# A change to a kernel

A Trainium2 kernel in raw Bass. Each change is traced through the code before it is run; then its result is given, and at the end why.

## The inputs

From the reference program:

~~~python
kernel_name = 'mk_audio_tower_d1_tok_audfeat512_r4_428c8b'
~~~

The reference program's inputs, by name, type and shape:

~~~text
x: float32 [16, 512, 128]
L0_tok_W0: float32 [128, 1024]
L0_tok_b0: float32 [128]
L0_tok_pos0: float32 [1, 127, 128]
L0_tok_W1: float32 [128, 2048]
L0_tok_b1: float32 [128]
L0_tok_pos1: float32 [1, 63, 128]
L0_tok_W2: float32 [128, 4096]
L0_tok_b2: float32 [128]
L0_tok_pos2: float32 [1, 31, 128]
L0_tok_scale_emb: float32 [3, 128]
L0_attn_w_qkv: float32 [384, 128]
L0_attn_w_agg: float32 [128, 128]
L0_attn_b_agg: float32 [128]
L0_ffn_expert_weights: float32 [1024, 2]
L0_ffn_expert_indices: int32 [1024, 2]
L0_ffn_w1: float32 [8, 128, 512]
L0_ffn_w2: float32 [8, 512, 128]
~~~

## The kernel

This version passes the check below. Parts that the changes do not touch are left out, as marked.

~~~python
from contextlib import ExitStack
import concourse.bass as bass
from concourse import mybir
F32 = mybir.dt.float32
F32R = mybir.dt.float32r
I32 = mybir.dt.int32
U32 = mybir.dt.uint32
ALU = mybir.AluOpType
ACT = mybir.ActivationFunctionType
AX_X = mybir.AxisListType.X
P = 128
BATCH, CTX = 16, 512
PATCHES = (8, 16, 32)
N_SCALE = tuple((CTX - p) // (p // 2) + 1 for p in PATCHES)
N_AT = (0, N_SCALE[0], N_SCALE[0] + N_SCALE[1])
N = sum(N_SCALE)
N0, N1 = P, N - P
TILE_N = (N0, N1)
NE = N + 1
TAPS = sum(PATCHES)
TAP_AT = (0, PATCHES[0], PATCHES[0] + PATCHES[1])
GROUP = 8
GROUPS = BATCH // GROUP
# ... lines 24 to 29 stand in the diff
FFN_B = -(-T_FFN // N)
FJ = 2 * FFN_B
COLS = FJ * TOP_K
def ffn_rows(b, t):
    return max(0, min(TILE_N[t], T_FFN - N * b - P * t))
# ... lines 35 to 42 stand in the diff
assert TILES_BEFORE[-1] == N_TILES
WT_PARTS = ((0, 4), (4, 8), (8, 16), (16, 24), (24, 32), (32, 40), (40, 48), (48, 56))
X_SUBS = (1, 1)
X_PARTS = tuple((g, 0, 128 * m, 128 * m + 128) for g in range(GROUPS) for m in range(4))
UNITS = tuple(u for g in range(GROUPS) for u in (
# ... lines 48 to 62 stand in the diff
def steps_of(u):
    scale, g, pieces = UNITS[u]
    return [(u, k, i, c) for i in range(len(pieces)) for k in range(3) for c in range(PATCHES[scale])]
LEFT = [s for u in range(FIRST, len(UNITS)) for s in steps_of(u)]
def unit_ends():
# ... lines 68 to 74 stand in the diff
                    ends[(c, half)] = s[0]
            at += much
    assert at == len(LEFT), (at, len(LEFT))
# ... lines 78 to 82 left out
def w_parts_for(scale):
    return 1 + max(n for n, (lo, hi) in enumerate(WT_PARTS) if lo < TAP_AT[scale] + PATCHES[scale])
def x_parts_for(scale, g, piece):
    first, n, b0, nb = piece
    end = (first + n - 1) * (PATCHES[scale] // 2) + PATCHES[scale]
    size = GROUP // X_SUBS[g]
    subs = range(b0 // size, (b0 + nb - 1) // size + 1)
    return 1 + max(m for m, (gg, sub, lo, hi) in enumerate(X_PARTS) if gg == g and sub in subs and lo < end)
def build(nc, x0, x1, wt, pos, bias, wqkv, wagg, bagg, consts, ew, ei, w1, w2, out):
    with ExitStack() as ctx:
        def sb(name, shape, dt=F32):
            return ctx.enter_context(nc.sbuf_tensor(name, shape, dt))
        def sem(name):
            return ctx.enter_context(nc.semaphore(name))
        x_of = (x0, x1)
        bias_sb = sb("bias_sb", [P, 6])
        comb = sb("comb", [P, N])
        wqkv_sb = sb("wqkv_sb", [P, 5, P])
        wagg_sb = sb("wagg_sb", [P, P])
        bagg_sb = sb("bagg_sb", [P, P])
        c_sb = sb("c_sb", [P, C_END])
# ... lines 104 to 126 left out
        o_sb = sb("o_sb", [P, 2, P])
        o_T = sb("o_T", [P, N])
# ... lines 129 to 139 stand in the diff
        lt_t = sb("lt_t", [P, EXPERTS, EXPERTS])
        base_e = sb("base_e", [P, EXPERTS])
        end_e = sb("end_e", [P, EXPERTS])
        base_s = sb("base_s", [P, EXPERTS])
        slot_f = sb("slot_f", [P, COLS])
        slot_u = sb("slot_u", [P, COLS], U32)
# ... lines 146 to 159 stand in the diff
                nc.sbuf_tensor("x_hi1", x_shape(1), F32R) as x_hi1, \
                nc.sbuf_tensor("w_raw", [P, TAPS, P], F32) as w_raw, \
                nc.sbuf_tensor("w_hi", [P, TAPS, P], F32R) as w_hi:
            pass
        with nc.sbuf_tensor("x_lo0", x_shape(0), F32R) as x_lo0, \
                nc.sbuf_tensor("x_gap0", x_shape(0), F32), \
                nc.sbuf_tensor("x_lo1", x_shape(1), F32R) as x_lo1, \
# ... lines 167 to 169 left out
        x_raw, x_hi, x_lo = (x_raw0, x_raw1), (x_hi0, x_hi1), (x_lo0, x_lo1)
        w1_sb = sb("w1_sb", [P, EXPERTS, FFN])
# ... lines 172 to 190 stand in the diff
        zero_set, z_cleared = sem("zero_set"), sem("z_cleared")
        pads_set, psum_set = sem("pads_set"), sem("psum_set")
        consts_r = sem("consts_r")
        comb_ready = sem("comb_ready")
        w_hi_ready, w_lo_ready = sem("w_hi_ready"), sem("w_lo_ready")
        x_hi_ready, x_lo_ready = sem("x_hi_ready"), sem("x_lo_ready")
        tok_done, hT_ready = sem("tok_done"), sem("hT_ready")
        h_turned, h_ready = sem("h_turned"), sem("h_ready")
        stats_ready, mv_ready = sem("stats_ready"), sem("mv_ready")
        eps_added, rstd_ready, hb_ready = sem("eps_added"), sem("rstd_ready"), sem("hb_ready")
        z_ready, z_turned, zT_ready = sem("z_ready"), sem("z_turned"), sem("zT_ready")
        q_done, k_done, v_done = sem("q_done"), sem("k_done"), sem("v_done")
        q_hi_ready, q_ready = sem("q_hi_ready"), sem("q_ready")
        k_hi_ready, k_ready, v_ready = sem("k_hi_ready"), sem("k_ready"), sem("v_ready")
        s1_done, max_ready = sem("s1_done"), sem("max_ready")
        max_placed, nmaxT_ready = sem("max_placed"), sem("nmaxT_ready")
        s2_done, probs_ready = sem("s2_done"), sem("probs_ready")
        pv_done, o_raw_ready, o_turned = sem("pv_done"), sem("o_raw_ready"), sem("o_turned")
        rden_ready, o_ready, on_turned, oT_ready = (
            sem("rden_ready"), sem("o_ready"), sem("on_turned"), sem("oT_ready"))
# ... lines 211 to 224 stand in the diff
        def _(sp):
            def load_wt(n):
                lo, hi = WT_PARTS[n]
# ... lines 228 to 245 stand in the diff
            load_wt(1)
            load_x(2)
# ... lines 248 to 271 stand in the diff
            def store_h1(b):
# ... lines 273 to 287 stand in the diff
                    for i in range(2):
                        sp.wait_ge(scattered[i], 16 * TOP_K * len([b for b, t in FFN_TILES if b % 2 == i]))
                    sp.wait_ge(tok_done, len(UNITS))
# ... lines 291 to 303 stand in the diff
                    store_h1(c - 1)
            sp.wait_ge(final_out, 32)
            for i in range(2):
                sp.wait_ge(stored[i], 32 * len([b for b in range(FFN_B, BATCH) if b % 2 == i]))
        @block.gpsimd
# ... lines 309 to 323 stand in the diff
                pool.wait_ge(mv_ready, b * 2 + 2)
                g.tensor_tensor(var_eps[:], mv[:, :, 1], eps_t[:], ALU.add).then_inc(eps_added, 1)
# ... lines 326 to 330 left out
                g.tensor_tensor(hb[:, b % 4], h_sb[:], bagg_sb[:].unsqueeze(1).to_broadcast([P, 2, P]),
                                ALU.add).then_inc(hb_ready, 1)
            def ffn_rstd(b):
                pool.wait_ge(mv2_ready, 2 * b + 2)
                g.tensor_tensor(var_eps2[:], mv2[:, :, 1], eps_t[:], ALU.add).then_inc(eps2_added, 1)
                pool.wait_ge(eps2_added, b + 1)
                g.tensor_tensor(rstd2[:], var_eps2[:], mhalf_t[:], ALU.pow).then_inc(rstd2_ready, 1)
            def scatter(b):
                pool.wait_ge(z2_ready, 2 * b + 2)
# ... lines 340 to 358 stand in the diff
                for i in range(lo, min(hi, ROUND_TILES[n])):
                    e = pool.value_load(te_i[0:1, TILES_BEFORE[n] + i:TILES_BEFORE[n] + i + 1],
                                        min_val=0, max_val=EXPERTS - 1)
                    if n:
                        pool.wait_ge(hid_done, TILES_BEFORE[n - 1] + i + 1)
                    g.tensor_copy(w1_now[:, i, :],
                                  w1_sb[:, bass.ds(e, 1), :].rearrange("p a f -> p (a f)")).then_inc(w1_ready, 1)
            for c in range(-2, BATCH):
                if 0 <= c - 2 < FFN_B:
                    scatter(c - 2)
# ... lines 369 to 385 stand in the diff
            def h_copy(b):
                act.wait_ge(h_turned, b + 1)
# ... lines 388 to 390 left out
                s.copy(h_sb[:], m_ps[:, 1, 0:2 * P].rearrange("p (t d) -> p t d", t=2)).then_inc(h_ready, 1)
            def zT_copy(b):
                act.wait_ge(z_turned, b + 1)
                s.copy(zT[:], m_ps[:, 2, 0:N]).then_inc(zT_ready, 1)
# ... lines 395 to 418 left out
            def gelu(n, i):
                if not (0 <= n < ROUNDS and i < ROUND_TILES[n]):
                    return
                act.wait_ge(hid_done, TILES_BEFORE[n] + i + 1)
# ... lines 423 to 426 left out
            def hi_w(n):
                lo, hi = WT_PARTS[n]
                act.wait_ge(wt_in[n], 16)
                s.copy(w_hi[:, lo:hi], w_raw[:, lo:hi]).then_inc(w_hi_ready, 1)
# ... lines 431 to 437 stand in the diff
            hi_w(1)
            hi_x(2)
            hi_x(3)
            hi_w(2)
            hi_w(3)
            hi_w(4)
# ... lines 444 to 449 stand in the diff
            hi_x(7)
            act.wait_ge(consts_in, 16)
# ... lines 452 to 482 left out
        def _(dve):
            v = nc.vector
            v.memset(m_ps[:], 0.0).then_inc(psum_set, 1)
            def hT_evac(u):
                scale, g, pieces = UNITS[u]
                bank = s_ps[:, u] if u < FIRST else e_ps
                dve.wait_ge(tok_done, u + 1)
                at = 0
                for i, (first, n, b0, nb) in enumerate(pieces):
                    a = UNIT_AT[scale] + first
                    size = GROUP // X_SUBS[g]
                    subs = max(1, nb // size)
                    ps = bank[:, at:at + n * nb].rearrange("p (s n b) -> p s b n", s=subs, n=n)
                    at += n * nb
                    ins = v.tensor_tensor(
                        hT[:, g, b0:b0 + nb, a:a + n].rearrange("p (s b) n -> p s b n", s=subs), ps,
                        comb[:, a:a + n].unsqueeze(1).unsqueeze(1).to_broadcast([P, subs, nb // subs, n]),
                        ALU.add)
                ins.then_inc(hT_ready, 1)
            def lo_w(n):
                lo, hi = WT_PARTS[n]
                dve.wait_ge(w_hi_ready, n + 1)
                v.tensor_tensor(w_lo[:, lo:hi], w_raw[:, lo:hi], w_hi[:, lo:hi].bitcast(F32),
                                ALU.subtract).then_inc(w_lo_ready, 1)
# ... lines 507 to 514 stand in the diff
                ins.then_inc(route, 1)
                dve.wait_ge(route, steps[0])
            def prepare_consts():
# ... lines 518 to 523 stand in the diff
                    v.tensor_scalar(cs, cs, bias_sb[:, i:i + 1], bias_sb[:, 3 + i:4 + i], ALU.add,
                                    ALU.add).then_inc(comb_ready, 1)
                for a in ahead:
# ... lines 527 to 557 stand in the diff
                                ALU.is_le)
                link(v.tensor_tensor(rank[:], rank[:], onehot[:], ALU.mult))
                v.tensor_reduce(te_f[:], te_t[:], AX_X, ALU.add)
                link(v.tensor_reduce(slot_f[:], rank[:], AX_X, ALU.add))
                v.tensor_copy(slot_u[:], slot_f[:])
                v.tensor_scalar(te_i[:], te_f[:], float(EXPERTS - 1), None, ALU.min).then_inc(routed, 1)
# ... lines 564 to 591 left out
            def maxima(b, blk):
                n = TILE_N[blk]
                dve.wait_ge(s1_done, 2 * b + blk + 1)
                for f in range(2):
                    src = s_ps[0:n, 2 * f:2 * f + 2, 0:2 * NE].rearrange("p t (u n) -> p t u n", u=2)[:, :, :, 0:N]
# ... lines 597 to 611 left out
            def residual(b):
# ... lines 613 to 620 left out
                v.tensor_tensor(dst, m_ps[:, 2, 0:2 * P].rearrange("p (t d) -> p t d", t=2),
                                hb[:, b % 4], ALU.add).then_inc(h1_ready, 1)
            def ffn_stats(b):
                dve.wait_ge(h1_ready, b + 1)
                for t in range(2):
                    v.bn_stats(stats2[:, t, :], h1k[:, b, t, :]).then_inc(stats2_ready, 1)
                dve.wait_ge(stats2_ready, 2 * b + 2)
                for t in range(2):
                    v.bn_aggr(mv2[:, t, :], stats2[:, t, :]).then_inc(mv2_ready, 1)
            def ffn_z(b):
                dve.wait_ge(rstd2_ready, b + 1)
# ... lines 632 to 663 stand in the diff
            lo_w(0)
            lo_w(1)
            lo_x(2)
# ... lines 667 to 686 stand in the diff
                if 0 <= c < BATCH:
                    maxima(c, 0)
                if (c - 1, 1) in UNIT_ENDS:
                    hT_evac(UNIT_ENDS[(c - 1, 1)])
# ... lines 691 to 694 left out
                y_evac(n - 1)
                if 0 <= c < BATCH:
# ... lines 697 to 702 stand in the diff
                    zsT_evac(n + 1)
                if 0 <= c + 1 < BATCH:
                    q_low(c + 1)
                if c + 2 < BATCH:
                    ln_stats(c + 2)
                if 0 <= c + 1 < BATCH:
# ... lines 709 to 724 stand in the diff
                scale, g, pieces = UNITS[u]
                first, n, b0, nb = pieces[i]
                st, t = PATCHES[scale] // 2, TAP_AT[scale] + c
                size = GROUP // X_SUBS[g]
# ... lines 729 to 744 stand in the diff
                    mm.then_inc(tok_done, 1)
            def tok_waits(u, k, i):
                scale, g, pieces = UNITS[u]
                if k == 0:
# ... lines 749 to 751 left out
                    pe.wait_ge(x_hi_ready, x_parts_for(scale, g, pieces[i]))
# ... lines 753 to 757 left out
            def tok_some(much):
                for _ in range(much):
                    u, k, i, c = left.pop(0)
                    if c == 0:
                        tok_waits(u, k, i)
                    tok(u, k, i, c)
# ... lines 764 to 779 left out
            def project_q(b):
# ... lines 781 to 783 left out
                for u in range(2):
                    mm = pe.matmul(m_ps[:, 0, u * N:(u + 1) * N], wqkv_sb[:, u, :], zT[:], start=True, stop=True)
                mm.then_inc(q_done, 1)
            def project_k(b):
# ... lines 788 to 791 left out
                for u in range(2):
                    mm = pe.matmul(m_ps[:, 1, u * N:(u + 1) * N], wqkv_sb[:, 2 + u, :], zT[:], start=True, stop=True)
# ... lines 794 to 799 left out
            def four(dst, a, b, blk, u, start, stop):
                n = TILE_N[blk]
                for t in range(HALF):
                    rs = slice(32 * t, 32 * t + 32)
                    mm = pe.matmul(dst[0:n, t, u * NE:(u + 1) * NE], a[rs, u, P * blk:P * blk + n],
                                   b[rs, u, :], start=start, stop=stop)
                return mm
            def s1(b, blk):
                if blk == 0:
                    pe.wait_ge(q_ready, b + 1)
                    pe.wait_ge(k_ready, b + 1)
                    if b:
# ... lines 812 to 818 stand in the diff
                for u in range(2):
                    four(s_ps, q, kh, blk, u, True, False)
                    mm = four(s_ps, q, kl, blk, u, False, True)
                mm.then_inc(s1_done, 1)
            def place_max(b):
# ... lines 824 to 826 left out
                for blk in range(2):
                    n = TILE_N[blk]
                    w = P if blk == 0 else NE - P
                    mm = pe.matmul(m_ps[:, 1, P * blk:P * blk + w], nmax[0:n, blk].rearrange("p t r -> p (t r)"),
                                   ident_r[0:n, 0:w], start=True, stop=True)
                mm.then_inc(max_placed, 1)
            def s2(b, blk):
                q, kh, kl = q_a[:, b % 2], k_hi[:, b % 2], k_lo[:, b % 2]
                if blk == 1:
                    pe.wait_ge(probs_ready, 4 * b + 2)
                n = TILE_N[blk]
                for u in range(2):
                    four(s_ps, kh, q, blk, u, True, False)
                    four(s_ps, kl, q, blk, u, False, False)
                    pe.wait_ge(nmaxT_ready, b + 1)
                    for t in range(HALF):
                        rs = slice(32 * t, 32 * t + 32)
                        mm = pe.matmul(s_ps[0:n, t, u * NE:(u + 1) * NE], sel_r[rs, u, 0:n], nmaxT[rs, :],
                                       start=False, stop=True)
                mm.then_inc(s2_done, 1)
            def pv(b):
                pe.wait_ge(probs_ready, b * 4 + 4)
                pe.wait_ge(v_ready, min(b + 2, BATCH))
                for r in range(2):
                    bank = m_ps[:, 0, r * N:(r + 1) * N]
                    for blk in range(2):
                        n = TILE_N[blk]
                        for t in range(HALF):
                            mm = pe.matmul(bank[32 * t:32 * t + 32, :], v_aug[0:n, b % 2, blk, HALF * r + t, :],
                                           probs[0:n, blk, t, r, 0:N], start=(blk == 0), stop=(blk == 1))
                mm.then_inc(pv_done, 1)
            def o_turn(b):
# ... lines 859 to 863 left out
                for t in range(2):
                    n = TILE_N[t]
                    for r in range(2):
                        mm = pe.transpose(m_ps[0:n, 2, 256 * t + P * r:256 * t + P * (r + 1)],
# ... lines 868 to 878 left out
            def zs_turn(n):
                if not 0 <= n < ROUNDS:
                    return
                pe.wait_ge(zs_in, 16 * (n + 1))
                if n:
                    pe.wait_ge(hidT_ready, TILES_BEFORE[n])
                else:
# ... lines 886 to 892 stand in the diff
                    return
                pe.wait_ge(zsT_ready, n + 1)
                pe.wait_ge(w1_ready, TILES_BEFORE[n] + i + 1)
                if i == 0:
                    pe.wait_ge(k_ready, min(E0 + n + 1, BATCH))
                elif i == 1:
                    if n:
                        pe.wait_ge(y_ready, n)
                else:
                    pe.wait_ge(hidT_ready, TILES_BEFORE[n] + i - 1)
                for c in range(FC):
                    mm = pe.matmul((e_ps if i % 2 else m_ps[:, 1])[:, c * P:(c + 1) * P],
                                   w1_now[:, i, c * P:(c + 1) * P], zsT[:, i, :], start=True, stop=True)
                mm.then_inc(hid_done, 1)
            def down(n, lo, hi):
                if not 0 <= n < ROUNDS:
                    return
                for i in range(lo, min(hi, ROUND_TILES[n])):
                    e = pe.value_load(te_i[0:1, TILES_BEFORE[n] + i:TILES_BEFORE[n] + i + 1],
                                      min_val=0, max_val=EXPERTS - 1)
                    if i == 0:
                        pe.wait_ge(hidT_ready, TILES_BEFORE[n + 1])
                        pe.wait_ge(zsT_ready, min(n + 2, ROUNDS))
                    for c in range(FC):
                        mm = pe.matmul(e_ps[:, i * P:(i + 1) * P], hidT[:, i, c, :],
                                       w2_sb[:, bass.ds(e, 1), c, :].rearrange("p a d -> p (a d)"),
                                       start=(c == 0), stop=(c == FC - 1))
# ... lines 920 to 932 stand in the diff
                            for i, at in enumerate((C_ONES, C_TRI)):
                                pe.matmul(e_ps[:, i * cols:(i + 1) * cols], c_sb[:, at:at + P], oh,
                                          start=True, stop=True).then_inc(counted, 1)
# ... lines 936 to 938 left out
            pe.wait_ge(wqkv_in, 16)
            pe.wait_ge(agg_in, 32)
# ... lines 941 to 947 stand in the diff
                    z_turn(c + 1)
# ... lines 949 to 967 left out
                    h_turn(c + 2)
# ... lines 969 to 977 stand in the diff
                    on_turn(c - 1)
                tok_some(p3)
# ... lines 980 to 991 left out
def constants(np):
# ... lines 993 to 996 left out
    c[:, C_IOTA:C_IOTA + COLS * EXPERTS] = np.tile(np.arange(EXPERTS), COLS)
    c[:, C_THR:C_THR + P] = np.tile(np.arange(16) * P, EXPERTS)
    c[:, C_LT:C_LT + 64] = np.tril(np.ones((EXPERTS, EXPERTS)), -1).reshape(-1)
    c[:, C_TILE:C_TILE + N_TILES * EXPERTS] = np.repeat(np.arange(N_TILES), EXPERTS)
# ... lines 1001 to 1010 stand in the diff
    from concourse.bass_utils import run_bass_kernel_spmd
    a = {k: np.asarray(v) for k, v in inputs.items()}
    xt = a["x"].transpose(2, 0, 1).reshape(P, GROUPS, GROUP, CTX)
# ... lines 1014 to 1020 stand in the diff
        "pos": np.concatenate([a[f"L0_tok_pos{i}"][0] for i in range(3)], axis=0).T,
        "bias": np.stack([a[f"L0_tok_b{i}"] for i in range(3)]
                         + [a["L0_tok_scale_emb"][i] for i in range(3)], axis=1),
        "wqkv": np.concatenate([twice, qkv[:, 2].reshape(P, 1, P)], axis=1),
# ... lines 1025 to 1032 stand in the diff
    arrays = {k: np.ascontiguousarray(v) for k, v in arrays.items()}
    nc = bacc.Bacc("TRN2", target_bir_lowering=False, num_devices=1)
    aps = [nc.dram_tensor(k, v.shape, mybir.dt.from_np(v.dtype), kind="ExternalInput").ap() for k, v in arrays.items()]
    out = nc.dram_tensor("out", (BATCH, N, P), F32, kind="ExternalOutput").ap()
    build(nc, *aps, out)
    r = run_bass_kernel_spmd(nc, [arrays], core_ids=[0])
    return r.results[0]["out"]
~~~

## The check

Each version is built for the chip and then run in the instruction-level simulator with its race detector on. The run must end, and the outputs must be finite and agree with the reference within bounds. A version can fail by a data race, a semaphore race, a deadlock, NaN or inf, wrong values, a read of memory that it has not written, or a refusal by the build. The simulator fills memory that was never written with NaN and refuses most reads of bytes that still belong to an earlier tile.

## Change 1, to the kernel above

~~~diff
--- before.py
+++ after.py
@@ -24,6 +24,7 @@
 HEADS, DH = 8, 16
 HALF = HEADS // 2
 EPS = 1e-5
+PHASES = 4
 T_FFN, TOP_K, EXPERTS, FFN = 1024, 2, 8, 512
 FC = FFN // P
 N_TILES = T_FFN * TOP_K // P + EXPERTS - 1
@@ -35,8 +36,10 @@
 FFN_TILES = [(b, t) for b in range(FFN_B) for t in range(2) if ffn_rows(b, t)]
 def table(b, t):
     return FFN_B * t + b
+ROW = 132
+ID = P
 E0 = 7
-ROUND_TILES = (4, 4, 4, 4, 4, 3)
+ROUND_TILES = (3, 3, 3, 3, 3, 3, 3, 2)
 ROUNDS = len(ROUND_TILES)
 ROUND = max(ROUND_TILES)
 TILES_BEFORE = [sum(ROUND_TILES[:n]) for n in range(ROUNDS + 1)]
@@ -48,15 +51,16 @@
     (0, g, ((0, 63, 0, 8),)), (0, g, ((63, 64, 0, 8),)), (1, g, ((0, 63, 0, 8),)), (2, g, ((0, 31, 0, 8),))))
 FIRST = 4
 UNIT_AT = {0: 0, 1: 127, 2: 190}
-PLAN = {-2: (0, 12, 0, 0), -1: (4, 4, 0, 4), 0: (0, 12, 6, 6), 1: (0, 12, 6, 6), 2: (4, 8, 6, 6),
-        3: (0, 16, 8, 8), 4: (6, 10, 8, 8), 5: (6, 10, 8, 8)}
+PLAN = {-2: (0, 14, 0, 0, 0), -1: (2, 5, 0, 0, 3), 0: (0, 12, 2, 5, 5), 1: (0, 12, 2, 5, 5), 2: (4, 8, 2, 5, 5),
+        3: (0, 14, 4, 7, 7), 4: (6, 8, 4, 7, 7), 5: (6, 8, 4, 7, 7)}
 C_IDENT, C_TRI, C_ONES, C_IOTA = 0, P, 2 * P, 3 * P
 C_THR = C_IOTA + COLS * EXPERTS
 C_LT = C_THR + P
 C_TILE = C_LT + 64
 C_SGN = C_TILE + N_TILES * EXPERTS
 C_LOW = C_SGN + 1
-C_SEL = C_LOW + 1
+C_IDS = C_LOW + 1
+C_SEL = C_IDS + COLS + 1
 C_END = C_SEL + 2 * P
 def piece_cols(piece):
     return piece[1] * piece[3]
@@ -68,7 +72,7 @@
     ends, at = {}, 0
     for c in sorted(PLAN):
         for half in range(2):
-            much = PLAN[c][2 * half] + PLAN[c][2 * half + 1]
+            much = sum(PLAN[c][2:] if half else PLAN[c][:2])
             for s in LEFT[at:at + much]:
                 if s == steps_of(s[0])[-1]:
                     assert s is LEFT[at + much - 1], (c, half, s)
@@ -129,11 +133,12 @@
         h1 = sb("h1", [P, 2, 2, P])
         h1k = sb("h1k", [P, FFN_B, 2, P])
         ew_sb = sb("ew_sb", [P, FJ, TOP_K])
+        idx_u = sb("idx_u", [P, N_TILES], U32)
+        counts = sb("counts", [P, 2, COLS, EXPERTS])
         ei_sb = sb("ei_sb", [P, FJ, TOP_K], I32)
         ei_f = sb("ei_f", [P, COLS])
         onehot = sb("onehot", [P, COLS, EXPERTS])
         ahead = [sb(f"ahead{i}", [P, 16 + COLS, EXPERTS]) for i in range(2)]
-        in_tile = sb("in_tile", [P, COLS, EXPERTS])
         rank = sb("rank", [P, COLS, EXPERTS])
         cmp_t = sb("cmp_t", [P, EXPERTS, 16])
         tiles_e = sb("tiles_e", [P, EXPERTS])
@@ -146,14 +151,14 @@
         te_t = sb("te_t", [P, N_TILES, EXPERTS])
         te_f = sb("te_f", [P, N_TILES])
         te_i = sb("te_i", [P, N_TILES], I32)
-        zero = sb("zero", [P, P])
+        zero = sb("zero", [P, ROW])
         stats2 = sb("stats2", [P, 2, 6])
         mv2 = sb("mv2", [P, 2, 2])
         var_eps2 = sb("var_eps2", [P, 2])
         rstd2 = sb("rstd2", [P, 2])
-        z2 = sb("z2", [P, 2, 2, P])
+        z2 = sb("z2", [P, 2, 2, TOP_K, ROW])
         def x_shape(g):
-            return [P, X_SUBS[g], CTX, GROUP // X_SUBS[g]]
+            return [P, X_SUBS[g], PHASES, CTX // PHASES, GROUP // X_SUBS[g]]
         with nc.sbuf_tensor("x_raw0", x_shape(0), F32) as x_raw0, \
                 nc.sbuf_tensor("x_hi0", x_shape(0), F32R) as x_hi0, \
                 nc.sbuf_tensor("x_raw1", x_shape(1), F32) as x_raw1, \
@@ -172,19 +177,19 @@
         w2_sb = sb("w2_sb", [P, EXPERTS, FC, P])
         w1_now = sb("w1_now", [P, ROUND, FFN])
         hidT = sb("hidT", [P, ROUND, FC, P])
-        zs = sb("zs", [P, ROUND, P])
+        zs = sb("zs", [P, ROUND, ROW])
         zsT = sb("zsT", [P, ROUND, P])
         y_sb = sb("y_sb", [P, ROUND, P])
-        g_sb = sb("g_sb", [P, COLS, P])
+        g_sb = sb("g_sb", [P, FJ, TOP_K, P])
         s_ps = ctx.enter_context(nc.psum_tensor("s_ps", [P, 4, 512], F32))
         m_ps = ctx.enter_context(nc.psum_tensor("m_ps", [P, 3, 512], F32))
         e_ps = ctx.enter_context(nc.psum_tensor("e_ps", [P, 512], F32))
-        z_dram = nc.dram_tensor("z_slots", (N_TILES * P, P), F32, kind="Internal").ap()
-        y_dram = nc.dram_tensor("y_slots", (N_TILES * P, P), F32, kind="Internal").ap()
+        z_dram = nc.dram_tensor("z_slots", (N_TILES * P, ROW), F32, kind="Internal").ap()
+        y_dram = nc.dram_tensor("y_rows", (T_FFN * TOP_K + P, P), F32, kind="Internal").ap()
         ident = c_sb[:, C_IDENT:C_IDENT + P]
         consts_in, small_in = sem("consts_in"), sem("small_in")
         wqkv_in, agg_in = sem("wqkv_in"), sem("agg_in")
-        ei_set, idx_in, ew_in = sem("ei_set"), sem("idx_in"), sem("ew_in")
+        idx_in, ew_in = sem("idx_in"), sem("ew_in")
         x_in = [sem(f"x_in{m}") for m in range(len(X_PARTS))]
         wt_in = [sem(f"wt_in{s}") for s in range(len(WT_PARTS))]
         w1_in, w2_in = sem("w1_in"), sem("w2_in")
@@ -211,14 +216,16 @@
         agg_done, h1_ready = sem("agg_done"), sem("h1_ready")
         stored = [sem(f"stored{i}") for i in range(2)]
         route = sem("route")
-        onehot_ready, counted, routed = sem("onehot_ready"), sem("counted"), sem("routed")
+        onehot_ready, counted, counts_ready, routed = (
+            sem("onehot_ready"), sem("counted"), sem("counts_ready"), sem("routed"))
         stats2_ready, mv2_ready = sem("stats2_ready"), sem("mv2_ready")
         eps2_added, rstd2_ready, z2_ready = sem("eps2_added"), sem("rstd2_ready"), sem("z2_ready")
+        z2_twice, idx_ready = sem("z2_twice"), sem("idx_ready")
+        y_in = [sem(f"y_in{t}") for t in range(2)]
         scattered = [sem(f"scattered{i}") for i in range(2)]
         zs_in, zs_turned, zsT_ready = sem("zs_in"), sem("zs_turned"), sem("zsT_ready")
         w1_ready, hid_done, hidT_ready = sem("w1_ready"), sem("hid_done"), sem("hidT_ready")
         y_done, y_ready, y_out = sem("y_done"), sem("y_ready"), sem("y_out")
-        gathered = [sem(f"gathered{i}") for i in range(COLS // 4)]
         combined, final_out = sem("combined"), sem("final_out")
         block = ctx.enter_context(nc.Block())
         @block.sync
@@ -228,18 +235,8 @@
                 sp.dma_start(w_raw[:, lo:hi], wt[:, lo:hi]).then_inc(wt_in[n], 16)
             def load_x(m):
                 g, sub, lo, hi = X_PARTS[m]
-                sp.dma_start(x_raw[g][:, sub, lo:hi], x_of[g][:, sub, lo:hi]).then_inc(x_in[m], 16)
-            def load_ei():
-                sp.wait_ge(ei_set, 1)
-                whole = (FFN_B - 1) * N
-                for table_sb, dram, done in ((ei_sb, ei, idx_in), (ew_sb, ew, ew_in)):
-                    for t in range(2):
-                        n, last = TILE_N[t], ffn_rows(FFN_B - 1, t)
-                        sp.dma_start(table_sb[0:n, FFN_B * t:FFN_B * t + FFN_B - 1, :],
-                                     dram[0:whole].rearrange("(b n) k -> n b k", n=N)[P * t:P * t + n]
-                                     ).then_inc(done, 16)
-                        sp.dma_start(table_sb[0:last, FFN_B * t + FFN_B - 1, :],
-                                     dram[whole + P * t:whole + P * t + last, :]).then_inc(done, 16)
+                ms = slice(lo // PHASES, hi // PHASES)
+                sp.dma_start(x_raw[g][:, sub, :, ms], x_of[g][:, sub, :, ms]).then_inc(x_in[m], 16)
             load_wt(0)
             load_x(0)
             load_x(1)
@@ -248,24 +245,25 @@
             load_x(3)
             load_wt(2)
             load_wt(3)
-            sp.dma_start(c_sb[:], consts).then_inc(consts_in, 16)
+            load_wt(4)
+            load_wt(5)
             sp.dma_start(comb[:], pos).then_inc(small_in, 16)
             sp.dma_start(bias_sb[:], bias).then_inc(small_in, 16)
-            load_ei()
-            load_wt(4)
-            load_wt(5)
+            sp.dma_start(ei_sb[:], ei).then_inc(idx_in, 16)
+            sp.dma_start(c_sb[:], consts).then_inc(consts_in, 16)
             load_wt(6)
             load_wt(7)
+            sp.dma_start(wqkv_sb[:].rearrange("p w n -> p (w n)"), wqkv.rearrange("p w n -> p (w n)")).then_inc(wqkv_in, 16)
+            sp.dma_start(bagg_sb[:], bagg).then_inc(agg_in, 16)
+            sp.dma_start(wagg_sb[:], wagg).then_inc(agg_in, 16)
             load_x(4)
             load_x(5)
             load_x(6)
             load_x(7)
-            sp.dma_start(wqkv_sb[:].rearrange("p w n -> p (w n)"), wqkv.rearrange("p w n -> p (w n)")).then_inc(wqkv_in, 16)
-            sp.dma_start(bagg_sb[:], bagg).then_inc(agg_in, 16)
-            sp.dma_start(wagg_sb[:], wagg).then_inc(agg_in, 16)
-            sp.wait_ge(zero_set, 1)
+            sp.dma_start(ew_sb[:], ew).then_inc(ew_in, 16)
+            sp.wait_ge(zero_set, 2)
             sp.dma_start(z_dram.rearrange("(i p) d -> p i d", p=P),
-                         zero[:].unsqueeze(1).to_broadcast([P, N_TILES, P])).then_inc(z_cleared, 16)
+                         zero[:].unsqueeze(1).to_broadcast([P, N_TILES, ROW])).then_inc(z_cleared, 16)
             sp.wait_ge(tok_done, units_for(GROUP - 1))
             sp.dma_start(w1_sb[:], w1.rearrange("e h f -> h e f")).then_inc(w1_in, 16)
             sp.dma_start(w2_sb[:], w2.rearrange("e (c p) d -> p e c d", p=P)).then_inc(w2_in, 16)
@@ -273,15 +271,24 @@
                 sp.wait_ge(h1_ready, b + 1)
                 sp.dma_start(out[b][0:N0, :], h1[:, b % 2, 0, :]).then_inc(stored[b % 2], 16)
                 sp.dma_start(out[b][N0:N, :], h1[0:N1, b % 2, 1, :]).then_inc(stored[b % 2], 16)
-            def rows(dram, n):
-                return dram[TILES_BEFORE[n] * P:TILES_BEFORE[n + 1] * P, :].rearrange("(i p) d -> p i d", p=P)
             def load_zs(n):
                 if n:
                     sp.wait_ge(zs_turned, n)
-                sp.dma_start(zs[:, 0:ROUND_TILES[n], :], rows(z_dram, n)).then_inc(zs_in, 16)
-            def store_y(n):
-                sp.wait_ge(y_ready, n + 1)
-                sp.dma_start(rows(y_dram, n), y_sb[:, 0:ROUND_TILES[n], :]).then_inc(y_out, 16)
+                    sp.wait_ge(idx_ready, n)
+                sp.dma_start(zs[:, 0:ROUND_TILES[n], :],
+                             z_dram[TILES_BEFORE[n] * P:TILES_BEFORE[n + 1] * P, :].rearrange("(i p) d -> p i d", p=P)
+                             ).then_inc(zs_in, 16)
+            def load_y():
+                sp.wait_ge(y_out, 16 * N_TILES)
+                y = y_dram[0:T_FFN * TOP_K].rearrange("(n k) d -> n (k d)", k=TOP_K)
+                whole = (FFN_B - 1) * N
+                for t in range(2):
+                    n, last = TILE_N[t], ffn_rows(FFN_B - 1, t)
+                    g = g_sb[:, FFN_B * t:FFN_B * (t + 1)].rearrange("p b k d -> p b (k d)")
+                    sp.dma_start(g[0:n, 0:FFN_B - 1],
+                                 y[0:whole].rearrange("(b n) d -> n b d", n=N)[P * t:P * t + n]).then_inc(y_in[t], 16)
+                    sp.dma_start(g[0:last, FFN_B - 1],
+                                 y[whole + P * t:whole + P * t + last]).then_inc(y_in[t], 16)
             for c in range(BATCH + 1):
                 n = c - E0
                 if n == -1:
@@ -291,13 +298,12 @@
                     load_zs(0)
                 if n == 0:
                     load_zs(1)
-                if 0 < n <= ROUNDS:
-                    store_y(n - 1)
                 if 0 <= n < ROUNDS - 2:
                     load_zs(n + 2)
                 if c == BATCH:
-                    sp.wait_ge(combined, COLS)
+                    load_y()
                     for t in range(2):
+                        sp.wait_ge(combined, FFN_B * TOP_K * (t + 1))
                         sp.dma_start(out[0:FFN_B].rearrange("b n d -> n b d")[P * t:P * t + TILE_N[t]],
                                      h1k[0:TILE_N[t], :, t, :]).then_inc(final_out, 16)
                 if c > FFN_B:
@@ -309,15 +315,17 @@
         def _(pool):
             g = nc.gpsimd
             g.memset(zero[:], 0.0).then_inc(zero_set, 1)
-            g.memset(ei_sb[:], EXPERTS).then_inc(ei_set, 1)
             g.memset(eps_t[:], EPS)
             g.memset(mhalf_t[:], -0.5)
             for part in (q_a, k_hi, k_lo):
                 g.memset(part[:, :, :, N:NE].bitcast(F32), 0.0)
             g.memset(nmax[:].bitcast(F32), 0.0)
+            g.memset(z2[:], 0.0)
             g.memset(v_aug[:], 0.0).then_inc(pads_set, 1)
             pool.wait_ge(pads_set, 1)
             g.memset(v_aug[:, :, :, :, DH:DH + 1], 1.0).then_inc(pads_set, 1)
+            pool.wait_ge(consts_in, 16)
+            g.tensor_copy(zero[:, ID:ID + 1], c_sb[:, C_IDS + COLS:C_IDS + COLS + 1]).then_inc(zero_set, 1)
             def stage1(b):
                 if b == 0:
                     pool.wait_ge(agg_in, 32)
@@ -340,19 +348,27 @@
                 if b == 0:
                     pool.wait_ge(routed, 1)
                     pool.wait_ge(z_cleared, 16)
+                z = z2[:, b % 2]
+                g.tensor_copy(z[:, :, 1, 0:P], z[:, :, 0, 0:P]).then_inc(z2_twice, 1)
+                ids = c_sb[:, C_IDS:C_IDS + COLS].rearrange("p (t b k) -> p t b k", t=2, k=TOP_K)
+                g.tensor_copy(z[:, :, :, ID], ids[:, :, b, :]).then_inc(z2_twice, 1)
+                pool.wait_ge(z2_twice, 2 * b + 2)
                 for t in range(2):
                     n = ffn_rows(b, t)
                     for k in range(TOP_K):
                         col = table(b, t) * TOP_K + k
                         g.indirect_dma_start(
                             z_dram, bass.IndirectOffsetOnAxis(ap=slot_u[0:n, col:col + 1], axis=0),
-                            z2[0:n, b % 2, t, :], None).then_inc(scattered[b % 2], 16)
-            def gather(b, t, k):
-                n, col = ffn_rows(b, t), table(b, t) * TOP_K + k
-                g.indirect_dma_start(
-                    g_sb[0:n, col, :], None, y_dram,
-                    bass.IndirectOffsetOnAxis(ap=slot_u[0:n, col:col + 1], axis=0)
-                ).then_inc(gathered[col // 4], 16)
+                            z[0:n, t, k, :], None).then_inc(scattered[b % 2], 16)
+            def scatter_y(n):
+                if not 0 <= n < ROUNDS:
+                    return
+                pool.wait_ge(y_ready, n + 1)
+                pool.wait_ge(idx_ready, n + 1)
+                for i in range(ROUND_TILES[n]):
+                    at = TILES_BEFORE[n] + i
+                    g.indirect_dma_start(y_dram, bass.IndirectOffsetOnAxis(ap=idx_u[:, at:at + 1], axis=0),
+                                         y_sb[:, i, :], None).then_inc(y_out, 16)
             def fetch_w1(n, lo, hi):
                 if not 0 <= n < ROUNDS:
                     return
@@ -369,17 +385,13 @@
                 if c == E0 - 1:
                     pool.wait_ge(w1_in, 16)
                     pool.wait_ge(tok_done, len(UNITS))
+                scatter_y(c - E0 - 1)
                 fetch_w1(c - E0 + 1, 0, 2)
                 if c + 2 < BATCH:
                     stage1(c + 2)
                 fetch_w1(c - E0 + 1, 2, ROUND)
                 if 0 <= c - 1 < FFN_B:
                     ffn_rstd(c - 1)
-                if c == E0 + ROUNDS:
-                    pool.wait_ge(y_out, 16 * ROUNDS)
-                    for j in range(FJ):
-                        for k in range(TOP_K):
-                            gather(j % FFN_B, j // FFN_B, k)
         @block.scalar
         def _(act):
             s = nc.scalar
@@ -431,7 +443,12 @@
             def hi_x(m):
                 g, sub, lo, hi = X_PARTS[m]
                 act.wait_ge(x_in[m], 16)
-                s.copy(x_hi[g][:, sub, lo:hi], x_raw[g][:, sub, lo:hi]).then_inc(x_hi_ready, 1)
+                ms = slice(lo // PHASES, hi // PHASES)
+                s.copy(x_hi[g][:, sub, :, ms], x_raw[g][:, sub, :, ms]).then_inc(x_hi_ready, 1)
+            def counts_copy():
+                act.wait_ge(counted, 2)
+                s.copy(counts[:].rearrange("p a c e -> p (a c e)"),
+                       e_ps[:, 0:2 * COLS * EXPERTS]).then_inc(counts_ready, 1)
             hi_w(0)
             hi_x(0)
             hi_x(1)
@@ -444,6 +461,7 @@
             hi_w(5)
             hi_w(6)
             hi_w(7)
+            counts_copy()
             hi_x(4)
             hi_x(5)
             hi_x(6)
@@ -507,8 +525,9 @@
             def lo_x(m):
                 g, sub, lo, hi = X_PARTS[m]
                 dve.wait_ge(x_hi_ready, m + 1)
-                v.tensor_tensor(x_lo[g][:, sub, lo:hi], x_raw[g][:, sub, lo:hi],
-                                x_hi[g][:, sub, lo:hi].bitcast(F32), ALU.subtract).then_inc(x_lo_ready, 1)
+                ms = slice(lo // PHASES, hi // PHASES)
+                v.tensor_tensor(x_lo[g][:, sub, :, ms], x_raw[g][:, sub, :, ms],
+                                x_hi[g][:, sub, :, ms].bitcast(F32), ALU.subtract).then_inc(x_lo_ready, 1)
             steps = [0]
             def link(ins):
                 steps[0] += 1
@@ -518,6 +537,7 @@
                 dve.wait_ge(consts_in, 16)
                 v.tensor_copy(ident_r[:], ident).then_inc(consts_r, 1)
                 v.tensor_copy(sel_r[:].rearrange("p u n -> p (u n)"), c_sb[:, C_SEL:C_END]).then_inc(consts_r, 1)
+            def prepare_comb():
                 dve.wait_ge(small_in, 32)
                 for i in range(3):
                     cs = comb[:, N_AT[i]:N_AT[i] + N_SCALE[i]]
@@ -527,31 +547,31 @@
                     v.memset(a[:, 0:16, :], 0.0).then_inc(comb_ready, 1)
                 dve.wait_ge(comb_ready, 5)
             def route_onehot():
-                dve.wait_ge(idx_in, 64)
+                dve.wait_ge(idx_in, 16)
                 link(v.tensor_copy(ei_f[:], ei_sb[:].rearrange("p j k -> p (j k)")))
                 v.tensor_tensor(onehot[:], ei_f[:].unsqueeze(2).to_broadcast([P, COLS, EXPERTS]),
                                 c_sb[:, C_IOTA:C_IOTA + COLS * EXPERTS].rearrange("p (c e) -> p c e", e=EXPERTS),
                                 ALU.is_equal).then_inc(onehot_ready, 1)
-            def route_slots():
-                cols = COLS * EXPERTS
-                dve.wait_ge(counted, 2)
-                v.tensor_copy(in_tile[:].rearrange("p c e -> p (c e)"), e_ps[:, cols:2 * cols])
-                link(v.tensor_copy(ahead[0][:, 16:], e_ps[:, 0:cols].rearrange("p (c e) -> p c e", e=EXPERTS)))
+            def route_ahead():
+                dve.wait_ge(counts_ready, 1)
+                link(v.tensor_copy(ahead[0][:, 16:], counts[:, 0]))
                 at = 0
                 for d in (1, 2, 4, 8, 16):
                     link(v.tensor_tensor(ahead[1 - at][:, 16:], ahead[at][:, 16:],
                                          ahead[at][:, 16 - d:16 + COLS - d], ALU.add))
                     at = 1 - at
-                total = ahead[at][:, 15 + COLS, :]
+            def route_tiles():
+                total = ahead[1][:, 15 + COLS, :]
                 link(v.tensor_tensor(cmp_t[:], total.unsqueeze(2).to_broadcast([P, EXPERTS, 16]),
                                      c_sb[:, C_THR:C_THR + P].rearrange("p (e m) -> p e m", m=16), ALU.is_gt))
                 link(v.tensor_reduce(tiles_e[:], cmp_t[:], AX_X, ALU.add))
                 link(v.tensor_tensor(lt_t[:], tiles_e[:].unsqueeze(1).to_broadcast([P, EXPERTS, EXPERTS]),
                                      c_sb[:, C_LT:C_LT + 64].rearrange("p (e f) -> p e f", f=EXPERTS), ALU.mult))
                 link(v.tensor_reduce(base_e[:], lt_t[:], AX_X, ALU.add))
-                v.tensor_tensor(end_e[:], base_e[:], tiles_e[:], ALU.add)
-                v.tensor_scalar(base_s[:], base_e[:], float(P), None, ALU.mult)
-                link(v.tensor_tensor(rank[:], ahead[at][:, 15:15 + COLS, :], in_tile[:], ALU.add))
+                link(v.tensor_tensor(end_e[:], base_e[:], tiles_e[:], ALU.add))
+                link(v.tensor_scalar(base_s[:], base_e[:], float(P), None, ALU.mult))
+            def route_slots():
+                link(v.tensor_tensor(rank[:], ahead[1][:, 15:15 + COLS, :], counts[:, 1], ALU.add))
                 link(v.tensor_tensor(rank[:], rank[:], base_s[:].unsqueeze(1).to_broadcast([P, COLS, EXPERTS]), ALU.add))
                 v.tensor_tensor(te_t[:], end_e[:].unsqueeze(1).to_broadcast([P, N_TILES, EXPERTS]),
                                 c_sb[:, C_TILE:C_TILE + N_TILES * EXPERTS].rearrange("p (i e) -> p i e", e=EXPERTS),
@@ -632,32 +652,33 @@
                 if b >= 2:
                     dve.wait_ge(scattered[b % 2], 16 * TOP_K * 2 * (b // 2))
                 for t in range(2):
-                    v.tensor_scalar(z2[:, b % 2, t, :], h1k[:, b, t, :], mv2[:, t, 0:1], rstd2[:, t:t + 1],
+                    v.tensor_scalar(z2[:, b % 2, t, 0, 0:P], h1k[:, b, t, :], mv2[:, t, 0:1], rstd2[:, t:t + 1],
                                     ALU.subtract, ALU.mult).then_inc(z2_ready, 1)
-            def combine(lo, hi):
-                dve.wait_ge(ew_in, 64)
-                for col in range(lo, hi):
-                    j, k = col // TOP_K, col % TOP_K
-                    b, t = j % FFN_B, j // FFN_B
-                    n = ffn_rows(b, t)
-                    dve.wait_ge(gathered[col // 4], 64)
-                    if k:
-                        dve.wait_ge(combined, col)
-                    v.scalar_tensor_tensor(out=h1k[0:n, b, t, :], in0=g_sb[0:n, col, :], scalar=ew_sb[0:n, j, k:k + 1],
-                                           in1=h1k[0:n, b, t, :], op0=ALU.mult, op1=ALU.add).then_inc(combined, 1)
+            def combine(t):
+                dve.wait_ge(ew_in, 16)
+                dve.wait_ge(y_in[t], 32)
+                for k in range(TOP_K):
+                    for b in range(FFN_B):
+                        n, j = ffn_rows(b, t), table(b, t)
+                        if k:
+                            dve.wait_ge(combined, t * FFN_B * TOP_K + b + 1)
+                        v.scalar_tensor_tensor(out=h1k[0:n, b, t, :], in0=g_sb[0:n, j, k, :],
+                                               scalar=ew_sb[0:n, j, k:k + 1], in1=h1k[0:n, b, t, :],
+                                               op0=ALU.mult, op1=ALU.add).then_inc(combined, 1)
             def zsT_evac(n):
                 if not 0 <= n < ROUNDS:
                     return
                 m = ROUND_TILES[n]
                 dve.wait_ge(zs_turned, n + 1)
                 v.tensor_copy(zsT[:, 0:m, :].rearrange("p i s -> p (i s)"), e_ps[:, 0:m * P]).then_inc(zsT_ready, 1)
+                v.tensor_copy(idx_u[:, TILES_BEFORE[n]:TILES_BEFORE[n + 1]], zs[:, 0:m, ID]).then_inc(idx_ready, 1)
             def y_evac(n):
                 if not 0 <= n < ROUNDS:
                     return
                 m = ROUND_TILES[n]
                 dve.wait_ge(y_done, n + 1)
                 if n:
-                    dve.wait_ge(y_out, 16 * n)
+                    dve.wait_ge(y_out, 16 * TILES_BEFORE[n])
                 v.tensor_copy(y_sb[:, 0:m, :].rearrange("p i d -> p (i d)"), e_ps[:, 0:m * P]).then_inc(y_ready, 1)
             lo_x(0)
             lo_x(1)
@@ -667,20 +688,21 @@
             lo_x(3)
             lo_w(2)
             lo_w(3)
-            prepare_consts()
-            route_onehot()
+            prepare_comb()
             hT_evac(0)
             lo_w(4)
             lo_w(5)
+            prepare_consts()
+            route_onehot()
             lo_w(6)
             lo_w(7)
             hT_evac(1)
+            hT_evac(2)
+            route_ahead()
+            route_tiles()
             route_slots()
-            hT_evac(2)
             lo_x(4)
             lo_x(5)
-            lo_x(6)
-            lo_x(7)
             hT_evac(3)
             for c in range(-2, BATCH + 1):
                 n = c - E0
@@ -697,6 +719,8 @@
                     maxima(c, 1)
                 if (c, 0) in UNIT_ENDS:
                     hT_evac(UNIT_ENDS[(c, 0)])
+                if c == BATCH:
+                    combine(0)
                 if c - 1 >= 0:
                     norm(c - 1)
                 if n >= 0:
@@ -709,16 +733,17 @@
                     k_low(c + 1)
                 if c + 2 < BATCH:
                     ln_z(c + 2)
+                if c == -1:
+                    lo_x(6)
+                    lo_x(7)
                 if 0 <= c + 1 < BATCH:
                     v_copy(c + 1)
                 if c - 1 >= 0:
                     residual(c - 1)
                 if 0 <= c - 1 < FFN_B:
                     ffn_stats(c - 1)
-                if c == BATCH - 2:
-                    combine(0, COLS // 5 * 2)
-                if c == BATCH - 1:
-                    combine(COLS // 5 * 2, COLS)
+                if c == BATCH:
+                    combine(1)
         @block.tensor
         def _(pe):
             def tok(u, k, i, c):
@@ -729,16 +754,16 @@
                 s0, subs = b0 // size, max(1, nb // size)
                 w_part = w_lo if k == 2 else w_hi
                 x_part = x_lo[g] if k == 1 else x_hi[g]
-                q0 = first * st + c
+                m0, step = (first * st + c) // PHASES, st // PHASES
                 at = sum(piece_cols(p) for p in pieces[:i])
                 bank = s_ps[:, u] if u < FIRST else e_ps
-                qs = slice(q0, q0 + (n - 1) * st + 1, st)
+                ms = slice(m0, m0 + (n - 1) * step + 1, step)
                 if subs == 1:
                     dst = bank[:, at:at + n * nb].rearrange("p (n b) -> p n b", n=n)
-                    src = x_part[:, s0, qs, :]
+                    src = x_part[:, s0, c % PHASES, ms, :]
                 else:
                     dst = bank[:, at:at + n * nb].rearrange("p (s n b) -> p s n b", s=subs, n=n)
-                    src = x_part[:, s0:s0 + subs, qs, :]
+                    src = x_part[:, s0:s0 + subs, c % PHASES, ms, :]
                 mm = pe.matmul(dst, w_part[:, t, :], src,
                                start=(k == 0 and c == 0), stop=(k == 2 and c == PATCHES[scale] - 1))
                 if (u, k, i, c) == steps_of(u)[-1]:
@@ -812,7 +837,7 @@
                         pe.wait_ge(probs_ready, 4 * b)
                     else:
                         pe.wait_ge(hT_ready, FIRST)
-                        pe.wait_ge(routed, 1)
+                        pe.wait_ge(counts_ready, 1)
                 else:
                     pe.wait_ge(max_ready, 4 * b + 2)
                 q, kh, kl = q_a[:, b % 2], k_hi[:, b % 2], k_lo[:, b % 2]
@@ -886,7 +911,7 @@
                     pe.wait_ge(hT_ready, len(UNITS))
                     pe.wait_ge(w2_in, 16)
                 for i in range(ROUND_TILES[n]):
-                    mm = pe.transpose(e_ps[:, i * P:(i + 1) * P], zs[:, i, :], ident)
+                    mm = pe.transpose(e_ps[:, i * P:(i + 1) * P], zs[:, i, 0:P], ident)
                 mm.then_inc(zs_turned, 1)
             def hidden(n, i):
                 if not (0 <= n < ROUNDS and i < ROUND_TILES[n]):
@@ -920,13 +945,13 @@
                     if i == ROUND_TILES[n] - 1:
                         mm.then_inc(y_done, 1)
             pe.wait_ge(zero_set, 1)
-            for _ in range(12):
-                pe.matmul(e_ps[:, 0:P], zero[:], zero[:], start=True, stop=True)
+            for _ in range(16):
+                pe.matmul(e_ps[:, 0:P], zero[:, 0:P], zero[:, 0:P], start=True, stop=True)
             for u in range(FIRST):
                 for s in steps_of(u):
                     if s[3] == 0:
                         tok_waits(*s[0:3])
-                        if u == 2 and s[1:3] == (2, 0):
+                        if u == 3 and s[1:3] == (0, 0):
                             pe.wait_ge(consts_in, 16)
                             pe.wait_ge(onehot_ready, 1)
                             oh, cols = onehot[:].rearrange("p c e -> p (c e)"), COLS * EXPERTS
@@ -941,7 +966,7 @@
             for c in range(-2, BATCH + 1):
                 n = c - E0
                 here, ahead1, ahead2, behind = 0 <= c < BATCH, 0 <= c + 1 < BATCH, c + 2 < BATCH, c - 1 >= 0
-                p1, p2, p3, p4 = PLAN.get(c, (0, 0, 0, 0))
+                p1, p2, pm, p3, p4 = PLAN.get(c, (0, 0, 0, 0, 0))
                 if here:
                     s1(c, 0)
                 if ahead1:
@@ -969,9 +994,11 @@
                 tok_some(p2)
                 if here:
                     place_max(c)
-                    s2(c, 0)
                 if n >= 0:
                     zs_turn(n + 1)
+                tok_some(pm)
+                if here:
+                    s2(c, 0)
                 if ahead1:
                     project_k(c + 1)
                 if behind:
@@ -1001,10 +1028,21 @@
     lower = np.arange(P) % 32 >= DH
     c[:, C_SGN] = np.where(lower, -1.0, 1.0)
     c[:, C_LOW] = np.where(lower, 1.0, 0.0)
+    c[:, C_IDS + COLS] = T_FFN * TOP_K + np.arange(P)
+    for b, t in FFN_TILES:
+        token = N * b + P * t + np.arange(P)
+        for k in range(TOP_K):
+            c[:, C_IDS + table(b, t) * TOP_K + k] = token * TOP_K + k
     for t in range(HALF):
         for u in range(2):
             c[32 * t + u, C_SEL + P * u:C_SEL + P * (u + 1)] = 1.0
     return c
+def by_table(np, a, rest):
+    out = np.full((P, FJ, TOP_K), rest, a.dtype)
+    for b, t in FFN_TILES:
+        n, at = ffn_rows(b, t), N * b + P * t
+        out[0:n, table(b, t)] = a[at:at + n]
+    return out
 def kernel(**inputs):
     import numpy as np
     import concourse.bacc as bacc
@@ -1014,7 +1052,7 @@
     qkv = a["L0_attn_w_qkv"].T.reshape(P, 3, HEADS, DH)
     twice = np.repeat(qkv[:, 0:2].reshape(P, 2, 2, HALF, 1, DH), 2, axis=4).reshape(P, 4, P)
     arrays = {
-        **{f"x{g}": xt[:, g].reshape(P, X_SUBS[g], GROUP // X_SUBS[g], CTX).transpose(0, 1, 3, 2)
+        **{f"x{g}": xt[:, g].reshape(P, X_SUBS[g], GROUP // X_SUBS[g], CTX // PHASES, PHASES).transpose(0, 1, 4, 3, 2)
            for g in range(GROUPS)},
         "wt": np.concatenate([a[f"L0_tok_W{i}"].reshape(P, p, P).transpose(2, 1, 0)
                               for i, p in enumerate(PATCHES)], axis=1),
@@ -1025,8 +1063,8 @@
         "wagg": a["L0_attn_w_agg"].T,
         "bagg": np.broadcast_to(a["L0_attn_b_agg"][None, :], (P, P)),
         "consts": constants(np),
-        "ew": a["L0_ffn_expert_weights"],
-        "ei": a["L0_ffn_expert_indices"],
+        "ew": by_table(np, a["L0_ffn_expert_weights"], 0),
+        "ei": by_table(np, a["L0_ffn_expert_indices"], EXPERTS),
         "w1": a["L0_ffn_w1"],
         "w2": a["L0_ffn_w2"],
     }
~~~

### Trace

1. Hunks in order.
- Constants: `PHASES=4`, `ROW=132`, `ID=128`, `ROUND_TILES` 8 rounds (3×7+2=23), five-part `PLAN`, `C_IDS`.
- Buffers: new `idx_u`, `counts`; `in_tile` gone; `zero`, `zs`, `z_dram` rows 132 wide; `z2` gains a k axis; x phased; `y_dram` 2176 rows.
- Semaphores: `counts_ready`, `z2_twice`, `idx_ready`, `y_in` added; `ei_set`, `gathered` removed.
- SP: loads reordered, `zero_set` 2, `load_zs` waits `idx_ready`, `load_y` replaces `store_y`.
- Pool: `z2` memset, id column into `zero`, id copies in `scatter`, `scatter_y`.
- ACT: `counts_copy`.
- DVE: routing split, `combine(t)`, `idx_u` copy, `lo_x(6,7)` moved into c=-1.
- PE: phased `src`, counting at u=3, `s1` waits `counts_ready`, `zs_turn` ahead of `s2(c,0)`, `tok_some(pm)`.
- Host: ids, `by_table`, x transpose.

2. Counts. N_SCALE=(127,63,31), N=221, FFN_B=5, FJ=10, COLS=20, N_TILES=23. `ffn_rows(4,0)`=128, `ffn_rows(4,1)`=1024−884−128=12. LEFT per unit is 24, 24, 48, 96 = 192. PLAN sums: 14+10=24 ends with c=-1 half 1; 24 ends c=0; 24+24 ends c=2; 32×3 ends c=5. All four ends fall on half 1, so the assertions hold. `counts` holds 320 columns, within one bank.

3. Phased x. Strides 4, 8, 16 are multiples of 4, so position first·st+c has phase c%4 and index (first·st+c)//4. Unit 1, c=5: 63·4+5=257, m0=64, phase 1; 64·4+1=257 agrees. The last index is (126·4+7)//4=127, in range. The host transpose (0,1,4,3,2) yields [P,sub,phase,m,b], matching `x_shape`.

4. Start-up: can `counts_copy` before `hi_x(4)` close a cycle? ACT waits `counted`≥2; PE issues the counting at u=3 after `onehot_ready`. DVE before `route_onehot` needs `hT_evac(0)` and `lo_w(4,5)`, fed by PE unit 0 and ACT `hi_w(5)`, which precedes `counts_copy`. PE units 0–2 need `lo_w` up to part 3 (taps <24) and `lo_x(0..3)`, all earlier on DVE. No cycle. `route_onehot` reads `c_sb` after `prepare_consts` has waited `consts_in`. `prepare_comb` clears `ahead` before `route_ahead`.

5. `e_ps` after counting. ACT reads it; the next PE write is `tok` of unit 4 at c=-2, p2=14, before any `s1`, so the `counts_ready` wait in `s1(0,0)` does not guard it. Is it open? `tok_waits(4,0,0)` has `pe.wait_ge(x_hi_ready, x_parts_for(...))`: piece (0,63) of g=1 ends at 62·4+8=256, part m=5, value 6. `hi_x(5)` follows `counts_copy` on ACT, whose queue the Trainium skill, "PSUM — Partial Sum Buffer", states is strict FIFO. That wait closes it.

6. Moved `lo_x(6,7)`. Unit 4 needs `x_lo_ready` 6 only, already issued. Unit 5 needs 8 and starts at c=0 (p2=12); DVE issues both in c=-1, after `ln_z(1)`, which depends on no PE work of c=0. No hang here.

7. `zero`. Pool memsets it (`zero_set`=1) and later writes `zero[:, ID:ID + 1]` (`zero_set`=2). Both increments come from Pool, so waits 1 and 2 are unambiguous. PE reads only `zero[:, 0:P]` after wait 1; SP reads all 132 columns after wait 2. Between the two Pool writes lies `pool.wait_ge(pads_set, 1)`, on a later Pool instruction's completion; both are on the same partitions and thus the same cores. `z2`'s memset precedes the `pads_set` increments likewise; the DVE write reaches it through `rstd2_ready` from Pool. Closed.

8. `scatter(b)`. The copy reads `z[:,:,0,0:P]` after `z2_ready` 2b+2; the DMAs wait `z2_twice` 2b+2. Reuse at b=2: `ffn_z` waits `scattered[0]`≥64, and Pool's copies follow `z2_ready`, so the old DMA reads are done. `ids` order (t b k) equals `table(b,t)*TOP_K+k`. Valid ids are 0..2047; unused slots carry 2048+p, distinct within one 128-row tile.

9. `zs` reuse. `load_zs(n)` now waits `zs_turned` n and `idx_ready` n, covering PE's and DVE's reads of round n−1. The `idx_u` copy reads `zs` after `zs_turned` n+1, which follows PE's `zs_in` wait. SP at c=7 calls `load_zs(1)`, then `load_zs(2)` waiting `idx_ready` 2 from `zsT_evac(1)` at c=7, which needs no later `load_zs` than `load_zs(1)`. With E0=7, n runs −9..9; `y_evac(7)` and `scatter_y(7)` land at c=15, inside Pool's `range(-2, BATCH)`.

10. `scatter_y` destinations. Each padding slot p of any tile carries id 2048+p. Round 0 issues three `indirect_dma_start(y_dram, ...idx_u[:, at:at + 1])` with no wait between them. An expert's last tile is partly filled, and tiles past the total are wholly padding. 2048 rows in 23×128=2944 slots leave 896 padding slots. Do two DMAs of one round write the same row? With about 256 rows an expert takes 2 or 3 tiles, totalling about 20; the tail tiles 21 and 22 (round 7) are then both padding and both write rows 2048..2175. The Trainium skill, "DMA: Bandwidth & Descriptors", states that two DMAs on one queue are not ordered, and only a completion wait orders them. Across rounds the chain `y_out` → `y_evac` → `y_ready` orders them; within a round nothing does. If the total were 23, eight partial tiles in eight rounds could avoid it, which the data make unlikely. This is an unordered write-write on DRAM rows that are never read. Whether the detector tracks indirect rows per index, the Trainium skill does not say.

11. `y_out` waits. `y_evac(n)` waits 16·TILES_BEFORE[n]; round n's DMAs need `y_ready` n+1, which follows that wait, so the value equals all issued DMAs. `load_y` waits 16·23=368, the full count. `y_in[t]` 32 is also full.

12. `combine(t)`. k=0 increments t·10+1..5; k=1, b waits t·10+b+1, its own k=0 write. SP waits 10, then 20. `load_y` comes at c=16 before `store_h1(15)`; `residual(15)` needs the store of b=13, issued at c=14. `g_sb` rows beyond `last` are neither loaded nor read. All 2048 real rows of `y_dram` get written once.

13. `zs_turn(n+1)` ahead of `s2(c,0)`. It waits `hidT_ready` TILES_BEFORE[n+1] from ACT's gelus, and `e_ps` must be free of `y_evac(n-1)`. The ACT order and the middle of the PE loop are left out, so a cycle with the exp of `s2` is not decidable here. Round 0 is guarded by `hT_ready` 8. `tok_some(pm)` is nonzero only for c≤5, before any `zs_turn`.

14. Operands and space. fp32→uint32 copy has exact integers below 2^24; Pool touches SBUF only. `w1_now` and `hidT` shrink by 2 KiB each; `z2` grows about 2.1 KiB; the full total cannot be formed.

15. Weighing. Indices, counts and start-up waits close. The one open fault is step 10: padding rows 2048..2175 of `y_dram` written by several `scatter_y` DMAs of one round with no wait, very likely in round 7. Values stay correct, so only the race detector can fail it. The forecast is a data race there, with a pass as the next most likely result.

Verdict before the run: it fails with a data race (chance of passing: 42 in 100).

### Result

The version failed with a data race.

~~~text
RaceCondition: Single-core race (core 0)
WRITE(y_rows) without proper synchronization with prior op WRITE(y_rows) that updates y_out to 112, but this WRITE only waited on y_out >= 96. Both are SDMA packets (numbered per (queue, engine) ring, over the whole run, in the order their producers registered them): prior is packet #26 on SWDGE queue 0 (qPoolDynamic) engine 15; current is packet #28 on SWDGE queue 0 (qPoolDynamic) engine 15: same ring (engine 15), but no packet from #26 up to (not including) #28 carries DMB or WB, and a bit on the later packet itself orders nothing before it. Remedy: DMB or WB on the earlier packet (or one be [cut]
Prior Instruction I-578 :  PL DMACopy out=[dt.float32@y_rows_set:[[128, 2176], [1, 128]]] in=[dt.float32@y_sb_set:[[384, 128], [1, 128]], dt.uint32@idx_u_set+6:[[23, 128], [1, 1]], R[Pool_last_index_576]] queue=qPoolDynamic mode=Copy oob_is_err=True cce_op=AluOpType.bypass single_packet=False ant_dge_precooked=False  update:S[y_out]+=16
Current Instruction I-584 :  PL DMACopy out=[dt.float32@y_rows_set:[[128, 2176], [1, 128]]] in=[dt.float32@y_sb_set+256:[[384, 128], [1, 128]], dt.uint32@idx_u_set+8:[[23, 128], [1, 1]], R[Pool_last_index_582]] queue=qPoolDynamic mode=Copy oob_is_err=True cce_op=AluOpType.bypass single_packet=False ant_dge_precooked=False  update:S[y_out]+=16
~~~

## Trying a fix

Step 10 found it: `y_out` 112 is 16·7, tile 6, and the writer reading `idx_u` column 8 is tile 8, both in round 2, covered only by the 96 of `y_evac(2)`. Each DMA must wait for all earlier ones; waiting in `scatter_y` keeps the shared padding rows.

~~~diff
--- before.py
+++ after.py
@@ -368,4 +368,6 @@
                 for i in range(ROUND_TILES[n]):
                     at = TILES_BEFORE[n] + i
+                    if i:
+                        pool.wait_ge(y_out, 16 * at)
                     g.indirect_dma_start(y_dram, bass.IndirectOffsetOnAxis(ap=idx_u[:, at:at + 1], axis=0),
                                          y_sb[:, i, :], None).then_inc(y_out, 16)
~~~

Before tile `at`, exactly `at` DMAs have been issued, so 16·at is their full count and every earlier write has landed. The first tile of a round is covered through `y_evac` and `y_ready`. The waits depend only on DMAs already issued, so they add no cycle, and no buffer grows. The remaining risk is a fault hidden later in the run, in `load_y`, `combine` or a left-out line. Chance of passing: 85 in 100.

The patched version passed the check.

The run confirms that ordering one round's scatters removes the race and that no other fault fails this check; the patched version was not run on a chip. The patch cures the fault with more order than needed: scatters that share no row now wait too, which gives up their overlap within a round. "Each DMA must wait for all earlier ones" is too strong: a separate padding id per slot, with a larger `y_dram`, would also remove the conflict.

## Why change 1 failed

The deciding rule comes from the message and from the Trainium skill, "DMA: Bandwidth & Descriptors": a write is not ordered after an earlier DMA's write by sharing its queue and engine; a completion wait orders them. Before the change `store_y` wrote `y_dram` in disjoint tile rows. By the code, `load_y` reads only `y_dram[0:T_FFN * TOP_K]`, so the output on a chip would be unharmed (not run).

The trace in hindsight. Step 10 decided it. Steps 10 and 15 guessed the place from data not printed, "very likely in round 7"; the pair reported is in round 2, which does not show round 7 free of the fault. That earlier unwaited pairs, such as tiles 0 and 1, drew no report suggests that the detector follows indirect rows by index. The patched version's pass cannot test this on `y_dram`, since it orders all the `scatter_y` DMAs. Step 12 is right that `store_h1(c - 1)` issues b=13 at c=14, but the waits of `residual` are left out, so the dependence on that store was inferred. Step 13 also rested on left-out ACT and PE lines; the patched version ran to its end, so the simulator met no cycle there.

To carry over. When an indirect scatter sends padding rows to dummy destination ids, check that the ids differ across all DMAs in flight together, not only within one DMA, or that a completion wait stands between the DMAs that share an id; a shared queue does not order their writes.
